# A change to a kernel

A Trainium2 kernel in raw Bass. Each change is traced through the code before it is run; then its result is given, and at the end why.

## The inputs

From the reference program:

~~~python
kernel_name = 'mk_conv_seq_d2_conv_nchw512_r2_0c22c0'
~~~

The reference program's inputs, by name, type and shape:

~~~text
x: float32 [4, 256, 32, 32]
L0_conv_Wb: float32 [256, 256]
L0_conv_Wc: float32 [256, 256]
L0_conv_Wd: float32 [256, 256]
L0_conv_gamma: float32 [1]
L1_conv_gamma: float32 [256]
L1_conv_beta: float32 [256]
L1_conv_wq: float32 [256, 256]
L1_conv_bq: float32 [256]
L1_conv_wk: float32 [256, 256]
L1_conv_bk: float32 [256]
L1_conv_wv: float32 [256, 256]
L1_conv_bv: float32 [256]
L1_conv_wp: float32 [256, 256]
L1_conv_bp: float32 [256]
~~~

## The kernel

This version passes the check below. Parts that the changes do not touch are left out, as marked.

~~~python
from contextlib import ExitStack
import concourse.bass as bass
from concourse import mybir
F32 = mybir.dt.float32
F32R = mybir.dt.float32r
ALU = mybir.AluOpType
ACT = mybir.ActivationFunctionType
AX_X = mybir.AxisListType.X
P = 128
IMAGES = 4
C = 256
KT = C // P
N = 1024
H = 512
NT = N // P
HEADS = 4
HD = C // HEADS
PAIRS = HEADS // 2
GROUP = C // 32
EPS = 1e-5
QSCALE = HD ** -0.5
T0_IMAGE = NT
T1_IMAGE = HEADS * NT
T1_BASE = IMAGES * T0_IMAGE
LAG = 2
FIRST_A = ["a0", "a1", "a2", "a3"]
TAIL0 = ["av0", "t6", "av1", "t7", "y0", "y1", "av2", "next_a0", "av3", "next_a1",
         "y2", "next_a2", "y3", "next_a3"]
TAIL0_LAST = ["av0", "t6", "next_qk0", "av1", "t7", "next_qk1", "y0", "y1", "av2", "next_qk2",
              "av3", "next_qk3", "y2", "next_qk4", "y3", "next_qk5"]
LAYER0 = [n for n in TAIL0 if n not in ("t6", "t7")]
LAYER0_LAST = ["gn0", "gn1"] + [n for n in TAIL0_LAST if n not in ("t6", "t7")]
STEPS1 = {
    0: ["qk6"], 1: ["v0"], 2: ["qk7"], 3: ["v1"], 4: ["v2"], 5: ["v3"],
    6: [("prev_out2", 0, 2)], 7: [("prev_out2", 1, 2)], 8: [("prev_out3", 0, 2)], 9: [("prev_out3", 1, 2)],
    10: ["first_gn0"], 12: ["first_gn1"],
    21: ["next_qk0"], 22: ["out0"], 23: ["next_qk1"], 24: [("out1", 0, 2)],
    25: [("out1", 1, 2), ("next_qk2", 0, 2)], 26: [("next_qk2", 1, 2)], 27: ["next_qk3"],
    29: ["next_qk4"], 30: [("next_qk5", 0, 2)], 31: [("next_qk5", 1, 2)],
}
AV_PARTS = 4
for step in range(T1_IMAGE):
    head_half = (step // AV_PARTS - 1) % 8
    av = ("prev_" if step < AV_PARTS else "") + f"av{head_half}"
    STEPS1.setdefault(step, []).append((av, step % AV_PARTS, AV_PARTS))
STEPS1_ALL = [g for step in range(T1_IMAGE) for g in STEPS1[step]]
LAYER1 = [g if isinstance(g, str) else g[0] for g in STEPS1_ALL if isinstance(g, str) or g[1] == g[2] - 1]
PAIR_ENDS = ["prev_av7", "av1", "av3", "av5"]
EPILOGUE = ["prev_av7", "prev_out2", "prev_out3"]
STEP_EPILOGUE = [("prev_out2", 0, 2), "prev_av7", ("prev_out2", 1, 2), "prev_out3"]
NORM_STEPS0 = [3, 4, 5, 6]
NORM_STEPS1 = [7, 10, 13, 16]
X_HALVES = 2
XT_PARTS = 4
XT_STEPS = [2, 3, 4, 5]
class Plan:
    def __init__(self, names, base, parity, first=False, last=False, ring=True):
        self.names = [n for n in names if not (first and n.startswith("prev_"))
                      and not (last and n.startswith("next_"))
                      and (first or not n.startswith("first_"))]
        self.base, self.parity, self.first, self.last, self.ring = base, parity, first, last, ring
    def has(self, name):
        return name in self.names
    def number(self, name):
        return self.base + self.names.index(name)
    def bank(self, name):
        if not self.ring:
            is_av = [n for n in self.names[self.names.index(name):] if "av" in n]
            if name in is_av or not is_av:
                return int(name[-1]) % 2
            return 1 - int(is_av[0][-1]) % 2
        return (self.parity + self.names.index(name)) % 2
    def before(self, name):
        if self.ring:
            return self.number(name) - 2
        same = [n for n in self.names[:self.names.index(name)] if self.bank(n) == self.bank(name)]
        if same:
            return self.number(same[-1])
        return self.base - (2 if name == "prev_av7" else 1)
    def until(self, name, kinds):
        return sum(n.removeprefix("prev_").removeprefix("next_").removeprefix("first_").startswith(kinds)
                   for n in self.names[:self.names.index(name) + 1])
PLAN_FIRST_A = Plan(FIRST_A, KT, KT)
# ... lines 84 to 90 left out
BASE_EPILOGUE = BASE1_LAST + len(PLAN1_LAST.names)
PLAN_EPILOGUE = Plan(EPILOGUE, BASE_EPILOGUE, BASE_EPILOGUE, ring=False)
def plan0(i, last=False):
    return Plan(LAYER0_LAST if last else LAYER0, BASE0 + len(LAYER0) * i, BASE0)
def plan1(i):
    if isinstance(i, int) and i == 0:
        return PLAN1_FIRST
    if isinstance(i, int) and i == IMAGES - 1:
        return PLAN1_LAST
    return Plan(LAYER1, BASE1_MID + GROUPS1 * (i - 1), BASE1_MID, ring=False)
EXP_CREDIT = 2
TRANS_CREDIT = 4
SPLIT_CREDIT = 2
GROUP_CREDIT = 6
EVAC_CREDIT = 2
FREE_CREDIT = 1
BQ, BK, BV, BP, GNW, GNB, GAMMA = 0, 2, 4, 6, 8, 10, 12
NVEC = 13
GN_SETS = [(0, IMAGES - 1), (IMAGES - 1, IMAGES)]
WEIGHTS = ["b", "c", "d", "q", "k", "v", "p"]
LATER_WEIGHTS = WEIGHTS[2:]
def products(his, los):
    (ah, bh), (al, bl) = his, los
    return [(ah, bh), (al, bh), (ah, bl)]
def build(nc, x, xT, weights, vecs, out):
    y_dram = nc.dram_tensor("y_scratch", (IMAGES, KT, P, N), F32, kind="Internal").ap()
    ctx = ExitStack()
    with ctx:
        def sb(name, shape, dt=F32, scope=ctx):
            return scope.enter_context(nc.sbuf_tensor(name, shape, dt))
        def sem(name):
            return ctx.enter_context(nc.semaphore(name))
# ... lines 123 to 174 left out
        qk = sb("qk", [P, 2, 2, H], F32R)
        v_st = sb("v_st", [P, NT, HEADS, 2, HD], F32R)
        o_sum = sb("o_sum", [P, 2, H])
        o_hi = sb("o_hi", [P, KT, H], F32R)
        o_lo = sb("o_lo", [P, KT, H], F32R)
        y_res = sb("y_res", [P, 2, H])
        scores = ctx.enter_context(nc.psum_tensor("scores", [P, 2, N], F32))
        trans = ctx.enter_context(nc.psum_tensor("trans", [P, 2, H], F32))
        acc = ctx.enter_context(nc.psum_tensor("acc", [P, 2, H], F32))
# ... lines 184 to 221 left out
        o_part = sem("o_part")
        o_high = sem("o_high")
        o_split = sem("o_split")
        yres_loaded = sem("yres_loaded")
        out_stored = sem("out_stored")
        pool_steps = sem("pool_steps")
        CHUNK_DMA = 4 * 16
        QK_IMAGE = 4 * CHUNK_DMA
        def image_groups(step):
            return [g if isinstance(g, str) else g[0] for g in step
                    if isinstance(g, str) or g[1] == g[2] - 1]
        def flat(ap):
            return ap.rearrange("p a b -> p (a b)")
        def pt_block(buf, half_slot, t, h):
            return buf[:, half_slot, 4 * h:4 * h + 4, (t % 4) * P:(t % 4 + 1) * P]
        def xT_part(buf, s):
            n, size = XT_STEPS.index(s), NT // XT_PARTS
            return buf[:, n * size:(n + 1) * size, :].rearrange("p a b -> p (a b)")
        def qk_bias(r):
            return vec[:, BK + r // 4:BK + r // 4 + 1] if r % 4 >= 2 else bq8[:, r // 4:r // 4 + 1]
        block = ctx.enter_context(nc.Block())
        @block.sync
        def _(sp):
# ... lines 245 to 248 left out
            def load_x(i):
                for half in range(X_HALVES):
                    cols = slice(half * H, (half + 1) * H)
                    sp.dma_start(x_raw[:, :, cols], x[i, :, :, cols].rearrange("k p n -> p k n")).then_inc(x_loaded[half], 16)
# ... lines 253 to 256 left out
            def evacuated(plan, name):
                sp.wait_ge(acc_evac, EVAC_CREDIT + plan.number(name) + 1)
            def restack(plan, name):
                r = int(name[-1])
                pair, is_k, half, slot = r // 4, r % 4 >= 2, r % 2, r % 2
                cols = slice(half * H, (half + 1) * H)
                evacuated(plan, name)
                for n in range(2):
                    head, rows = 2 * pair + n, slice(n * HD, (n + 1) * HD)
                    for u in range(2):
                        if is_k:
                            dst, src = k_st[u * HD:(u + 1) * HD, :, head, cols], qk[rows, slot, :, :]
                        else:
                            dst, src = q_st[u * HD:(u + 1) * HD, head, cols], qk[rows, slot, u, :]
                        sp.dma_start(dst.bitcast(F32), src.bitcast(F32)).then_inc(qk_stacked[slot], 16)
            def load_y(i):
                sp.dma_start(y_in[:, :, :, :], y_dram[i].rearrange("k p (a n) -> p k a n", a=2)).then_inc(y_loaded, 16)
# ... lines 274 to 296 left out
            def load_residual(i, half):
                sp.wait_ge(out_stored, FREE_CREDIT + 64 * i + 32 * half)
                for o in range(2):
                    sp.dma_start(y_res[:, o, :], y_dram[i, o, :, half * H:(half + 1) * H]).then_inc(yres_loaded, 16)
            def store(plan, name, i):
                n = int(name[-1])
                evacuated(plan, name)
                sp.dma_start(out[i, n % 2, :, (n // 2) * H:(n // 2 + 1) * H], y_res[:, n % 2, :]).then_inc(out_stored, 16)
            def image1(i):
                plan = plan1(i)
                restack(plan, "qk6")
                if plan.first:
                    sp.wait_ge(y_stored, FREE_CREDIT + IMAGES * 64)
                restack(plan, "qk7")
                if not plan.last:
                    sp.wait_ge(h_split, 4 * i + 4)
                    load_y(i + 1)
                if not plan.first:
                    store(plan, "prev_out2", i - 1)
                    store(plan, "prev_out3", i - 1)
                load_residual(i, 0)
                for name in plan.names:
                    if name.startswith("next_qk"):
                        restack(plan, name)
                    elif name.startswith("out"):
                        store(plan, name, i)
                load_residual(i, 1)
# ... lines 324 to 331 left out
        def _(pool):
            pool.sem_inc(o_split, FREE_CREDIT)
            nc.gpsimd.memset(ident[:, :], 0.0).then_inc(consts_ready, 1)
            nc.gpsimd.memset(gavg[:, :], 1.0 / GROUP).then_inc(consts_ready, 1)
            pool.wait_ge(consts_ready, 2)
            nc.gpsimd.affine_select(out=ident[:, :], in_=ident[:, :], compare_op=ALU.not_equal, fill=1.0,
                                    base=0, pattern=[[-1, P]], channel_multiplier=1).then_inc(consts_ready, 1)
            groups = gavg[:, :].rearrange("p (g c) -> p g c", c=GROUP)
            nc.gpsimd.affine_select(out=groups, in_=groups, compare_op=ALU.is_ge, fill=0.0, base=0,
                                    pattern=[[-GROUP, P // GROUP], [0, GROUP]], channel_multiplier=1).then_inc(consts_ready, 1)
            nc.gpsimd.memset(minus_half[:, :, :], -0.5).then_inc(consts_ready, 1)
            pool.wait_ge(consts_ready, 5)
            nc.gpsimd.affine_select(out=groups, in_=groups, compare_op=ALU.is_ge, fill=0.0, base=GROUP - 1,
                                    pattern=[[GROUP, P // GROUP], [0, GROUP]], channel_multiplier=-1).then_inc(consts_ready, 1)
            def wait_scalar(semaphore, value):
                pool.wait_ge(semaphore, value)
                pool.sem_inc(pool_steps, 1)
            def normalise(t0, t):
                wait_scalar(rsum_ready, t0 + t + 1)
                p = prob[:, t % 2, :]
                nc.gpsimd.tensor_scalar(p, p, rsum[:, t % 2:t % 2 + 1], 1.0, ALU.mult, ALU.mult)\
                    .then_inc(prob_ready, 1)
            def norm_chunk(n, c):
                k, half = c // 2, c % 2
                if c == 0:
                    wait_scalar(y_loaded, 16 * n + 16)
                    wait_scalar(gn_affine, n + 1)
                y = y_in[:, k, half, :]
                nc.gpsimd.tensor_scalar(y, y, gn_now[:, k:k + 1], gn_now[:, KT + k:KT + k + 1],
                                        ALU.mult, ALU.add).then_inc(h_full, 1)
            def norm_chunk_low(n, c):
                k, half = c // 2, c % 2
                pool.wait_ge(h_high, 4 * n + c + 1)
                dst = slice(half * H, (half + 1) * H)
                nc.gpsimd.tensor_tensor(h_lo[:, k, dst], y_in[:, k, half, :], h_hi[:, k, dst].bitcast(F32),
                                        ALU.subtract).then_inc(h_split, 1)
            def norm_root(n):
                images = slice(*GN_SETS[n])
                pool.wait_ge(gn_var_ready, n + 1)
                nc.gpsimd.tensor_tensor(gn_root[:, images, :], gn_var[:, images, :], minus_half[:, images, :],
                                        ALU.pow).then_inc(gn_root_ready, 1)
            def norm_step(n, steps, s, behind):
                if s - behind in steps:
                    norm_chunk_low(n, steps.index(s - behind))
                if s in steps:
                    norm_chunk(n, steps.index(s))
            with pool.Fori(0, IMAGES - 1) as i:
                for t in range(T0_IMAGE):
                    normalise(T0_IMAGE * i, t)
            for t in range(T0_IMAGE):
                if t == 2:
                    norm_root(0)
                normalise(T0_IMAGE * (IMAGES - 1), t)
                norm_step(0, NORM_STEPS0, t, 1)
            normalise(T1_BASE, 0)
            def pair_low(i, j):
                pool.wait_ge(o_high, 4 * i + j // 2 + 1)
                pair = (j // 2) % 2
                nc.gpsimd.tensor_tensor(o_lo[:, pair, :], o_sum[:, pair, :],
                                        o_hi[:, pair, :].bitcast(F32), ALU.subtract).then_inc(o_split, 1)
            def pairs_of(i, step):
                for name in image_groups(step):
                    if name in PAIR_ENDS:
                        pair_low(i - 1 if name == "prev_av7" else i, int(name[-1]))
            def image1(i):
                plan = plan1(i)
                for s in range(T1_IMAGE):
                    if s + 1 < T1_IMAGE or not plan.last:
                        normalise(T1_BASE + T1_IMAGE * i, s + 1)
                    if plan.first and s == 13:
                        norm_root(1)
                    if not plan.last:
                        norm_step(i + 1, NORM_STEPS1, s, 2)
                    if s > 0:
                        pairs_of(i, [g for g in STEPS1[s - 1] if plan.has(g if isinstance(g, str) else g[0])])
            image1(0)
            with pool.Fori(1, IMAGES - 1) as i:
                image1(i)
            image1(IMAGES - 1)
            pairs_of(IMAGES, STEP_EPILOGUE)
        @block.scalar
        def _(act):
            act.sem_inc(exp_ready, EXP_CREDIT)
            def wait_acc(number):
                act.wait_ge(acc_done, GROUP_CREDIT + number + 1)
            def exp(t0, t):
                act.wait_ge(max_ready, t0 + t + 1)
                act.wait_ge(transposed, TRANS_CREDIT + 2 * (t0 + t) - 2)
                nc.scalar.activation(prob[:, t % 2, :], scores[:, t % 2, :], ACT.Exp,
                                     bias=negmax[:, t % 2:t % 2 + 1], scale=1.0,
                                     accum_out=rowsum[:, t % 2:t % 2 + 1]).then_inc(exp_ready, 1)
            def trans_high(t0, t, av_before):
                if t % 4 == 0 and av_before is not None:
                    wait_acc(av_before)
                for h in range(2):
                    act.wait_ge(transposed, TRANS_CREDIT + 2 * (t0 + t) + h + 1)
                    nc.scalar.activation(pt_block(pt_hi, (t // 4) % 2, t, h),
                                         trans[:, h, :].rearrange("p (j n) -> p j n", n=P),
                                         ACT.Copy).then_inc(pt_high, 1)
            def weight_high(w):
                nc.scalar.activation(flat(w_hi[w]), flat(w_raw[w]), ACT.Copy,
                                     scale=QSCALE if w == "q" else 1.0).then_inc(w_high, 1)
            def x_part_high(i, half):
                act.wait_ge(x_loaded[half], 16 * i + 16)
                cols = slice(half * H, (half + 1) * H)
                nc.scalar.activation(x_hi[:, :, cols], x_raw[:, :, cols], ACT.Copy).then_inc(x_high, 1)
            def high(dst, plan, name):
                wait_acc(plan.number(name))
                nc.scalar.activation(dst, acc[:, plan.bank(name), :], ACT.Copy).then_inc(acc_high, 1)
            def a_high(plan, name):
                a = int(name[-1])
                high(a_hi[:, a % 2, (a // 2) * H:(a // 2 + 1) * H], plan, name)
# ... lines 444 to 456 left out
            def chunk_high(plan, name, i):
                r = int(name[-1])
                act.wait_ge(qk_stacked[r % 2], FREE_CREDIT + QK_IMAGE * i + CHUNK_DMA * (r // 2))
                wait_acc(plan.number(name))
                nc.scalar.activation(qk[:, r % 2, 0, :], acc[:, plan.bank(name), :], ACT.Identity,
                                     bias=qk_bias(r), scale=1.0).then_inc(acc_high, 1)
            def norm_chunk_high(n, c):
                k, half = c // 2, c % 2
                act.wait_ge(h_full, 4 * n + c + 1)
                nc.scalar.activation(h_hi[:, k, half * H:(half + 1) * H], y_in[:, k, half, :], ACT.Copy)\
                    .then_inc(h_high, 1)
            def image0(i, last):
                plan, t0 = plan0(i, last), T0_IMAGE * i
                def trans(t):
                    before = BASE0 + len(LAYER0) * (i - 1) + LAYER0.index("av3" if t >= 4 else "av1")
                    trans_high(t0, t, before)
# ... lines 473 to 498 left out
            def values_high(plan, name):
                v = int(name[-1])
                wait_acc(plan.number(name))
                for j in range(2):
                    ins = nc.scalar.activation(
                        v_st[:, 2 * v + j, :, 0, :],
                        acc[:, plan.bank(name), j * C:(j + 1) * C].rearrange("p (h d) -> p h d", d=HD), ACT.Copy)
                ins.then_inc(acc_high, 1)
            def output_rows(plan, name, i):
                j = int(name[-1])
                pair = (j // 2) % 2
                rows = slice((j % 2) * HD, (j % 2 + 1) * HD)
                wait_acc(plan.number(name))
                if j % 2 == 0:
                    act.wait_ge(o_split, FREE_CREDIT + 4 * i + max(j // 2 - 1, 0))
                nc.scalar.activation(o_sum[rows, pair, :], acc[HD:2 * HD, plan.bank(name), :], ACT.Identity,
                                     bias=vec[rows, BV + pair:BV + pair + 1], scale=1.0).then_inc(o_part, 1)
            def pair_high(plan, name, i):
                pair = (int(name[-1]) // 2) % 2
                act.wait_ge(acc_evac, EVAC_CREDIT + plan.number(name) + 1)
                nc.scalar.activation(o_hi[:, pair, :], o_sum[:, pair, :], ACT.Copy).then_inc(o_high, 1)
            def pairs_of(plan, step, i):
                for name in image_groups(step):
                    if plan.has(name) and name in PAIR_ENDS:
                        pair_high(plan, name, i - 1 if name == "prev_av7" else i)
            def evacuate(plan, step, i):
                for name in image_groups(step):
                    if not plan.has(name):
                        continue
                    if name.startswith("next_qk"):
                        chunk_high(plan, name, i + 1)
                    elif name.startswith("qk"):
                        chunk_high(plan, name, i)
                    elif name.startswith("v"):
                        values_high(plan, name)
                    elif name == "prev_av7":
                        output_rows(plan, name, i - 1)
                    elif name.startswith("av"):
                        output_rows(plan, name, i)
            for t in range(LAG):
                exp(T1_BASE, t)
            def image1(i):
                plan, t1 = plan1(i), T1_BASE + T1_IMAGE * i
                for s in range(T1_IMAGE):
                    j = s // 4
                    if j >= 2:
                        before = plan.number(f"av{j - 2}")
                    elif plan.first:
                        before = None
                    elif j == 1:
                        before = plan.number("prev_av7")
                    else:
                        before = plan.base - (LAYER1[::-1].index("av6") + 1)
                    trans_high(t1, s, before)
                    if s + LAG < T1_IMAGE or not plan.last:
                        exp(t1, s + LAG)
                    if not plan.last and s - 1 in NORM_STEPS1:
                        norm_chunk_high(i + 1, NORM_STEPS1.index(s - 1))
                    if s > 0:
                        pairs_of(plan, STEPS1[s - 1], i)
                    evacuate(plan, STEPS1[s], i)
            image1(0)
            with act.Fori(1, IMAGES - 1) as i:
                image1(i)
            image1(IMAGES - 1)
            evacuate(PLAN_EPILOGUE, STEP_EPILOGUE, IMAGES)
            pairs_of(PLAN_EPILOGUE, STEP_EPILOGUE, IMAGES)
        @block.vector
        def _(dve):
            dve.sem_inc(acc_evac, EVAC_CREDIT)
            dve.sem_inc(xT_split, FREE_CREDIT)
            dve.sem_inc(pt_split, SPLIT_CREDIT)
            def row_max(t0, t):
                dve.wait_ge(scores_ready, t0 + t + 1)
                nc.vector.tensor_reduce(negmax[:, t % 2:t % 2 + 1], scores[:, t % 2, :], AX_X, ALU.max,
                                        negate=True).then_inc(max_ready, 1)
            def recip(t0, t):
                dve.wait_ge(exp_ready, EXP_CREDIT + t0 + t + 1)
                nc.vector.reciprocal(rsum[:, t % 2:t % 2 + 1], rowsum[:, t % 2:t % 2 + 1]).then_inc(rsum_ready, 1)
            def trans_low(t0, t):
                for h in range(2):
                    dve.wait_ge(pt_high, 2 * (t0 + t) + h + 1)
                    slot = (t // 4) % 2
                    nc.vector.tensor_tensor(pt_block(pt_lo, slot, t, h),
                                            trans[:, h, :].rearrange("p (j n) -> p j n", n=P),
                                            pt_block(pt_hi, slot, t, h).bitcast(F32),
                                            ALU.subtract).then_inc(pt_split, 1)
            def wait_acc(number):
                dve.wait_ge(acc_done, GROUP_CREDIT + number + 1)
            links = [0]
            def link(instructions):
                for ins in instructions:
                    ins.then_inc(gn_chain, 1)
                links[0] += len(instructions)
                dve.wait_ge(gn_chain, links[0])
            def norm_channels(n):
                first, end = GN_SETS[n]
                for m in range(KT * first, KT * end):
                    nc.vector.bn_aggr(gn_mv[:, m // KT, m % KT, :], y_stats[:, m * 12:(m + 1) * 12])\
                        .then_inc(gn_stats, 1)
            def norm_deviations(n, plan, name="gn0"):
                images = slice(*GN_SETS[n])
                size = GN_SETS[n][1] - GN_SETS[n][0]
                avg = acc[:, plan.bank(name), 0:size * KT * 2].rearrange("p (i k v) -> p i k v", k=KT, v=2)
                wait_acc(plan.number(name))
                nc.vector.tensor_copy(gn_mean[:, images, :], avg[:, :, :, 0]).then_inc(gn_chain, 1)
                links[0] += 1
                nc.vector.tensor_copy(gn_var[:, images, :], avg[:, :, :, 1]).then_inc(acc_evac, 1)
                dve.wait_ge(gn_chain, links[0])
                link([nc.vector.tensor_tensor(gn_dev[:, images, :], gn_mv[:, images, :, 0], gn_mean[:, images, :],
                                              ALU.subtract)])
                nc.vector.tensor_tensor(gn_sqdev[:, images, :], gn_dev[:, images, :], gn_dev[:, images, :],
                                        ALU.mult).then_inc(gn_dev_ready, 1)
            def norm_variance(n, plan, name="gn1"):
                images = slice(*GN_SETS[n])
                size = GN_SETS[n][1] - GN_SETS[n][0]
                dev = acc[:, plan.bank(name), 0:size * KT].rearrange("p (i k) -> p i k", k=KT)
                wait_acc(plan.number(name))
                dve.wait_ge(acc_evac, EVAC_CREDIT + plan.number(name.replace("1", "0")) + 1)
                nc.vector.scalar_tensor_tensor(gn_var[:, images, :], dev, EPS, gn_var[:, images, :],
                                               ALU.add, ALU.add).then_inc(acc_evac, 1)
                dve.wait_ge(acc_evac, EVAC_CREDIT + plan.number(name) + 1)
                dve.sem_inc(gn_var_ready, 1)
            def norm_affine(n):
                first, end = GN_SETS[n]
                dve.wait_ge(gn_root_ready, n + 1)
                images = range(first, end)
                link([nc.vector.tensor_tensor(gn_scale[:, m, 0:KT], gn_root[:, m, :], vec[:, GNW:GNW + KT],
                                              ALU.mult) for m in images])
                link([nc.vector.tensor_tensor(gn_scale[:, m, KT:2 * KT], gn_mean[:, m, :],
                                              gn_scale[:, m, 0:KT], ALU.mult) for m in images])
                link([nc.vector.tensor_tensor(gn_scale[:, m, KT:2 * KT], vec[:, GNB:GNB + KT],
                                              gn_scale[:, m, KT:2 * KT], ALU.subtract) for m in images])
            def norm_next(m):
                nc.vector.tensor_copy(gn_now[:, :], gn_scale[:, m, :]).then_inc(gn_affine, 1)
            def weight_low(w):
                dve.wait_ge(w_high, WEIGHTS.index(w) + 1)
                nc.vector.scalar_tensor_tensor(flat(w_lo[w]), flat(w_raw[w]), QSCALE if w == "q" else 1.0,
                                               flat(w_hi[w]).bitcast(F32), ALU.mult, ALU.subtract).then_inc(w_split, 1)
            def x_part_low(i, half):
                dve.wait_ge(x_high, X_HALVES * i + half + 1)
                cols = slice(half * H, (half + 1) * H)
                nc.vector.tensor_tensor(x_lo[:, :, cols], x_raw[:, :, cols], x_hi[:, :, cols].bitcast(F32),
                                        ALU.subtract).then_inc(x_split, 1)
            def low(lo, hi, plan, name, highs):
                dve.wait_ge(acc_high, highs)
                nc.vector.tensor_tensor(lo, acc[:, plan.bank(name), :], hi.bitcast(F32),
                                        ALU.subtract).then_inc(acc_evac, 1)
            def a_low(plan, name, highs):
                a = int(name[-1])
                cols = slice((a // 2) * H, (a // 2 + 1) * H)
                low(a_lo[:, a % 2, cols], a_hi[:, a % 2, cols], plan, name, highs)
# ... lines 651 to 653 left out
            for ct in range(KT):
                dve.wait_ge(acc_high, ct + 1)
                nc.vector.tensor_tensor(wk_lo[:, ct, :], acc[:, ct, 0:C], wk_hi[:, ct, :].bitcast(F32),
                                        ALU.subtract).then_inc(acc_evac, 1)
            x_part_low(0, 1)
            for n, (name, w) in enumerate(zip(FIRST_A, LATER_WEIGHTS)):
# ... lines 660 to 662 left out
            dve.wait_ge(vec_loaded, 16)
            nc.vector.tensor_scalar(bq8[:, :], vec[:, BQ:BQ + 2], QSCALE, None, ALU.mult).then_inc(w_split, 1)
            HIGH0 = KT + len(FIRST_A)
            KINDS0, KINDS1 = ("a", "qk"), ("v", "qk")
            HIGH_IMAGE0 = plan0(0).until(LAYER0[-1], KINDS0)
            HIGH_LAYER0 = HIGH0 + HIGH_IMAGE0 * (IMAGES - 1) + plan0(IMAGES - 1, True).until(LAYER0_LAST[-1], KINDS0)
            HIGH_IMAGE1 = plan1(1).until(plan1(1).names[-1], KINDS1)
            def chunk_low(plan, name, highs):
                r = int(name[-1])
                dve.wait_ge(acc_high, highs)
                nc.vector.scalar_tensor_tensor(qk[:, r % 2, 1, :], acc[:, plan.bank(name), :], qk_bias(r),
                                               qk[:, r % 2, 0, :].bitcast(F32),
                                               ALU.add, ALU.subtract).then_inc(acc_evac, 1)
            def image0(i, last):
                plan, t0 = plan0(i, last), T0_IMAGE * i
                highs = HIGH0 + HIGH_IMAGE0 * i
                def result(a):
                    if a == 0:
                        dve.wait_ge(res_loaded, 64 * i + 64)
                    wait_acc(plan.number(f"y{a}"))
                    nc.vector.scalar_tensor_tensor(y_out[:, a, :], acc[:, plan.bank(f"y{a}"), :],
                                                   vec[:, GAMMA:GAMMA + 1], y_out[:, a, :],
                                                   ALU.mult, ALU.add).then_inc(acc_evac, 1)
                    dve.wait_ge(acc_evac, EVAC_CREDIT + plan.number(f"y{a}") + 1)
                    col = ((i * KT + a % 2) * 2 + a // 2) * 6
                    nc.vector.bn_stats(y_stats[:, bass.ds(col, 6)], y_out[:, a, :]).then_inc(y_ready, 1)
                if last:
                    dve.wait_ge(y_ready, 4 * (IMAGES - 1))
                    norm_channels(0)
                for s in range(T0_IMAGE):
# ... lines 693 to 697 left out
                    if s in XT_STEPS:
                        dve.wait_ge(xT_high, XT_PARTS * i + XT_STEPS.index(s) + 1)
                        nc.vector.tensor_tensor(xT_part(xT_lo, s), xT_part(xT_raw, s),
                                                xT_part(xT_hi, s).bitcast(F32), ALU.subtract).then_inc(xT_split, 1)
                    if last and s == 0:
                        norm_deviations(0, plan)
# ... lines 704 to 728 left out
            norm_channels(1)
            def values_low(plan, name, highs):
                v = int(name[-1])
                dve.wait_ge(acc_high, highs)
                for j in range(2):
                    ins = nc.vector.tensor_tensor(
                        v_st[:, 2 * v + j, :, 1, :],
                        acc[:, plan.bank(name), j * C:(j + 1) * C].rearrange("p (h d) -> p h d", d=HD),
                        v_st[:, 2 * v + j, :, 0, :].bitcast(F32), ALU.subtract)
                ins.then_inc(acc_evac, 1)
            def output_add(plan, name, i):
                j = int(name[-1])
                pair = (j // 2) % 2
                rows = slice((j % 2) * HD, (j % 2 + 1) * HD)
                dve.wait_ge(o_part, 8 * i + j + 1)
                nc.vector.tensor_tensor(o_sum[rows, pair, :], acc[0:HD, plan.bank(name), :],
                                        o_sum[rows, pair, :], ALU.add).then_inc(acc_evac, 1)
            def result(plan, name, i):
                n = int(name[-1])
                o = n % 2
                wait_acc(plan.number(name))
                dve.wait_ge(yres_loaded, 64 * i + 32 * (n // 2) + 32)
                nc.vector.scalar_tensor_tensor(y_res[:, o, :], acc[:, plan.bank(name), :],
                                               vec[:, BP + o:BP + o + 1], y_res[:, o, :],
                                               ALU.add, ALU.add).then_inc(acc_evac, 1)
            def evacuate(plan, step, i, highs_before):
                for name in image_groups(step):
                    if not plan.has(name):
                        continue
                    highs = highs_before + plan.until(name, KINDS1)
                    if name == "first_gn0":
                        norm_deviations(1, plan, name)
                    elif name == "first_gn1":
                        norm_variance(1, plan, name)
                    elif name.startswith(("next_qk", "qk")):
                        chunk_low(plan, name, highs)
                    elif name.startswith("v"):
                        values_low(plan, name, highs)
                    elif name == "prev_av7":
                        output_add(plan, name, i - 1)
                    elif name.startswith("av"):
                        output_add(plan, name, i)
                    elif name.startswith("prev_out"):
                        result(plan, name, i - 1)
                    else:
                        result(plan, name, i)
            row_max(T1_BASE, 0)
            recip(T1_BASE, 0)
            row_max(T1_BASE, 1)
            def image1(i):
                plan, t1 = plan1(i), T1_BASE + T1_IMAGE * i
                highs = HIGH_LAYER0 + HIGH_IMAGE1 * i
                for s in range(T1_IMAGE):
                    if s + 1 < T1_IMAGE or not plan.last:
                        recip(t1, s + 1)
                    if s + LAG < T1_IMAGE or not plan.last:
                        row_max(t1, s + LAG)
                    trans_low(t1, s)
                    if s == 1 and not plan.last:
                        dve.wait_ge(h_split, 4 * i + 4)
                        norm_next(i + 1)
                    if s == 15 and plan.first:
                        norm_affine(1)
                    evacuate(plan, STEPS1[s], i, highs)
            image1(0)
            with dve.Fori(1, IMAGES - 1) as i:
                image1(i)
            image1(IMAGES - 1)
            evacuate(PLAN_EPILOGUE, STEP_EPILOGUE, IMAGES, 0)
        @block.tensor
        def _(pe):
            pe.sem_inc(transposed, TRANS_CREDIT)
            pe.sem_inc(acc_done, GROUP_CREDIT)
            def run(dst, pairs, starts=True, stops=True):
                for n, (w, m) in enumerate(pairs):
                    ins = nc.tensor.matmul(dst, w, m, start=(starts and n == 0),
                                           stop=(stops and n == len(pairs) - 1))
                return ins
            def bank_free(plan, name):
                pe.wait_ge(acc_evac, EVAC_CREDIT + plan.before(name) + 1)
            def group(plan, name, pairs, cols=slice(0, H), part=0, parts=1):
                if part == 0:
                    bank_free(plan, name)
                size = len(pairs) // parts
                ins = run(acc[:, plan.bank(name), cols], pairs[part * size:(part + 1) * size],
                          part == 0, part == parts - 1)
                if part == parts - 1:
                    ins.then_inc(acc_done, 1)
            def evacuated(number):
                pe.wait_ge(acc_evac, EVAC_CREDIT + number + 1)
            def over_k(w, m):
                return [pair for k in range(KT)
                        for pair in products((w(0, k), m(0, k)), (w(1, k), m(1, k)))]
            def transpose_tile(t0, t):
                pe.wait_ge(prob_ready, t0 + t + 1)
                for h in range(2):
                    pe.wait_ge(pt_split, 2 * (t0 + t) + h + 1)
                    for b in range(4):
                        j = 4 * h + b
                        ins = nc.tensor.transpose(trans[:, h, b * P:(b + 1) * P],
                                                  prob[:, t % 2, j * P:(j + 1) * P], ident[:, :])
                    ins.then_inc(transposed, 1)
# ... lines 831 to 840 left out
            def a_group(plan, name):
                a = int(name[-1])
                group(plan, name, over_k(lambda part, k: abc(part, k, col(a % 2, P)),
                                         lambda part, k: (x_hi, x_lo)[part][:, k, col(a // 2, H)]))
# ... lines 845 to 849 left out
            def chunk(plan, name, part=0, parts=1):
                r = int(name[-1])
                wt = wk if r % 4 >= 2 else wq
                group(plan, name, over_k(lambda part, k: wt(part, k, col(r // 4, P)),
                                         lambda part, k: h_part(part, k, col(r % 2, H))),
                      part=part, parts=parts)
            def norm_group(plan, name, n, src, width):
                first, end = GN_SETS[n]
                rhs = src[:, first:end].rearrange("p i k v -> p (i k v)" if width == 2 else "p i k -> p (i k)")
                group(plan, name, [(gavg[:, :], rhs)], slice(0, (end - first) * KT * width))
            def image0(i, last):
                plan, t0 = plan0(i, last), T0_IMAGE * i
                def scores0(s):
                    pe.wait_ge(exp_ready, t0 + s + 1)
                    for mh in range(2):
                        ins = run(scores[:, s % 2, col(mh, H)],
                                  over_k(lambda part, k: (a_hi, a_lo)[part][:, k, col(s, P)],
                                         lambda part, k: (x_hi, x_lo)[part][:, k, col(mh, H)]))
                    ins.then_inc(scores_ready, 1)
                def values(n):
                    half, ct = n // 2, n % 2
                    if ct == 0:
                        pe.wait_ge(pt_split, SPLIT_CREDIT + 2 * t0 + 8 * (half + 1))
                    group(plan, f"av{n}", [
                        pair for j in range(NT)
                        for pair in products((xT_hi[:, j, col(ct, P)], pt_hi[:, half, j, :]),
                                             (xT_lo[:, j, col(ct, P)], pt_lo[:, half, j, :]))])
                def result(n):
                    if n % 2 == 0:
                        evacuated(plan.number(f"av{n + 1}"))
                    if n == 0:
                        pe.wait_ge(w_split, len(WEIGHTS) + 1)
                    group(plan, f"y{n}", over_k(
                        lambda part, k: wd(part, k, col(n % 2, P)),
                        lambda part, k: (u_hi, u_lo)[part][:, k, :]))
# ... lines 885 to 918 left out
            def project_v(plan, name):
                v = int(name[-1])
                bank_free(plan, name)
                for j in range(2):
                    ins = run(acc[:, plan.bank(name), col(j, C)],
                              over_k(lambda part, k: h_part(part, k, col(2 * v + j, P)),
                                     lambda part, k: wv(part, k, slice(0, C))))
                ins.then_inc(acc_done, 1)
            def values(plan, name, part, parts, t1):
                j = int(name[-1])
                if part == 0:
                    pe.wait_ge(pt_split, SPLIT_CREDIT + 2 * t1 + 8 * (j + 1))
                if name == "av0":
                    evacuated(plan.number(f"v{part}"))
                group(plan, name, [(v_st[:, b, j % 4, :, :].rearrange("p v d -> p (v d)"), src[:, j % 2, b, :])
                                   for b in range(NT) for src in (pt_hi, pt_lo)], part=part, parts=parts)
            def project_out(plan, name, i, part, parts):
                n = int(name[-1])
                if n % 2 == 0:
                    pe.wait_ge(o_split, FREE_CREDIT + 4 * i + n + (1 if part + 1 < parts else 2))
                group(plan, name, over_k(lambda part, k: wp(part, k, col(n % 2, P)),
                                         lambda part, k: (o_hi, o_lo)[part][:, k, :]), part=part, parts=parts)
            def run_groups(plan, step, i, t1):
                for g in step:
                    name, part, parts = g if not isinstance(g, str) else (g, 0, 1)
                    if not plan.has(name):
                        continue
                    if name == "next_qk0":
                        pe.wait_ge(h_split, 4 * i + 8)
                    if name == "first_gn0":
                        pe.wait_ge(gn_stats, KT * IMAGES)
                        norm_group(plan, name, 1, gn_mv, 2)
                    elif name == "first_gn1":
                        pe.wait_ge(gn_dev_ready, 2)
                        norm_group(plan, name, 1, gn_sqdev, 1)
                    elif name.startswith(("next_qk", "qk")):
                        chunk(plan, name, part, parts)
                    elif name == "prev_av7":
                        values(plan, name, part, parts, t1 - T1_IMAGE)
                    elif name.startswith("av"):
                        values(plan, name, part, parts, t1)
                    elif name.startswith("v"):
                        project_v(plan, name)
                    elif name.startswith("prev_out"):
                        project_out(plan, name, i - 1, part, parts)
                    else:
                        project_out(plan, name, i, part, parts)
            def scores1(i, t1, s):
                head, tile = (s // 4) % 4, 4 * (s // 16) + s % 4
                if s in (0, 8):
                    for slot in range(2):
                        pe.wait_ge(qk_stacked[slot], FREE_CREDIT + QK_IMAGE * i + CHUNK_DMA * (2 if s == 0 else 4))
                pe.wait_ge(exp_ready, t1 + s + 1)
                for mh in range(2):
                    ins = run(scores[:, s % 2, col(mh, H)],
                              [(q_st[:, head, col(tile, P)], k_st[:, part, head, col(mh, H)]) for part in range(2)])
                ins.then_inc(scores_ready, 1)
            for t in range(LAG):
                scores1(0, T1_BASE, t)
            def image1(i):
                plan, t1 = plan1(i), T1_BASE + T1_IMAGE * i
                for s in range(T1_IMAGE):
                    if plan.first and s == 0:
                        run_groups(plan, STEPS1[s], i, t1)
                    if s + LAG < T1_IMAGE:
                        scores1(i, t1, s + LAG)
                    elif not plan.last:
                        scores1(i + 1, t1 + T1_IMAGE, s + LAG - T1_IMAGE)
                    transpose_tile(t1, s)
                    if not (plan.first and s == 0):
                        run_groups(plan, STEPS1[s], i, t1)
# ... lines 990 to 994 left out
_IN = {"x": "x", "b": "L0_conv_Wb", "c": "L0_conv_Wc", "d": "L0_conv_Wd", "q": "L1_conv_wq",
       "k": "L1_conv_wk", "v": "L1_conv_wv", "p": "L1_conv_wp"}
def kernel(**inputs):
# ... lines 998 to 1014 left out
    t = {n: nc.dram_tensor(n, a.shape, F32, kind="ExternalInput").ap() for n, a in arrays.items()}
    out = nc.dram_tensor("out_0", (IMAGES, KT, P, N), F32, kind="ExternalOutput").ap()
# ... lines 1017 to 1020 left out
~~~

## The check

Each version is built for the chip and then run in the instruction-level simulator with its race detector on. The run must end, and the outputs must be finite and agree with the reference within bounds. A version can fail by a data race, a semaphore race, a deadlock, NaN or inf, wrong values, a read of memory that it has not written, or a refusal by the build. The simulator fills memory that was never written with NaN and refuses most reads of bytes that still belong to an earlier tile.

## Change 1, to the kernel above

~~~diff
--- before.py
+++ after.py
@@ -31,12 +31,11 @@
 LAYER0 = [n for n in TAIL0 if n not in ("t6", "t7")]
 LAYER0_LAST = ["gn0", "gn1"] + [n for n in TAIL0_LAST if n not in ("t6", "t7")]
 STEPS1 = {
-    0: ["qk6"], 1: ["v0"], 2: ["qk7"], 3: ["v1"], 4: ["v2"], 5: ["v3"],
-    6: [("prev_out2", 0, 2)], 7: [("prev_out2", 1, 2)], 8: [("prev_out3", 0, 2)], 9: [("prev_out3", 1, 2)],
-    10: ["first_gn0"], 12: ["first_gn1"],
-    21: ["next_qk0"], 22: ["out0"], 23: ["next_qk1"], 24: [("out1", 0, 2)],
-    25: [("out1", 1, 2), ("next_qk2", 0, 2)], 26: [("next_qk2", 1, 2)], 27: ["next_qk3"],
-    29: ["next_qk4"], 30: [("next_qk5", 0, 2)], 31: [("next_qk5", 1, 2)],
+    0: ["first_qk6"], 1: ["qk7"], 2: ["v0"], 3: ["v1"], 5: ["v2"], 6: ["v3"],
+    7: [("prev_out2", 0, 2)], 9: [("prev_out2", 1, 2)], 10: [("prev_out3", 0, 2)],
+    11: [("prev_out3", 1, 2)], 13: ["first_gn0"], 15: ["first_gn1"],
+    21: ["next_qk0"], 22: ["out0"], 23: ["next_qk1"], 25: ["next_qk2"], 26: ["next_qk3"],
+    27: ["out1"], 29: ["next_qk4"], 30: ["next_qk5"], 31: ["next_qk6"],
 }
 AV_PARTS = 4
 for step in range(T1_IMAGE):
@@ -46,10 +45,11 @@
 STEPS1_ALL = [g for step in range(T1_IMAGE) for g in STEPS1[step]]
 LAYER1 = [g if isinstance(g, str) else g[0] for g in STEPS1_ALL if isinstance(g, str) or g[1] == g[2] - 1]
 PAIR_ENDS = ["prev_av7", "av1", "av3", "av5"]
+SUM_BEHIND, PAIR_BEHIND = 1, 2
 EPILOGUE = ["prev_av7", "prev_out2", "prev_out3"]
 STEP_EPILOGUE = [("prev_out2", 0, 2), "prev_av7", ("prev_out2", 1, 2), "prev_out3"]
 NORM_STEPS0 = [3, 4, 5, 6]
-NORM_STEPS1 = [7, 10, 13, 16]
+NORM_STEPS1 = [7, 10, 14, 17]
 X_HALVES = 2
 XT_PARTS = 4
 XT_STEPS = [2, 3, 4, 5]
@@ -230,6 +230,13 @@
         def image_groups(step):
             return [g if isinstance(g, str) else g[0] for g in step
                     if isinstance(g, str) or g[1] == g[2] - 1]
+        def head_outputs(step):
+            return [name for name in image_groups(step) if "av" in name]
+        def other_groups(step):
+            return [name for name in image_groups(step) if "av" not in name]
+        def pair_difference(engine, pair):
+            engine.tensor_tensor(o_lo[:, pair, :], o_sum[:, pair, :], o_hi[:, pair, :].bitcast(F32),
+                                 ALU.subtract).then_inc(o_split, 1)
         def flat(ap):
             return ap.rearrange("p a b -> p (a b)")
         def pt_block(buf, half_slot, t, h):
@@ -304,8 +311,8 @@
                 sp.dma_start(out[i, n % 2, :, (n // 2) * H:(n // 2 + 1) * H], y_res[:, n % 2, :]).then_inc(out_stored, 16)
             def image1(i):
                 plan = plan1(i)
-                restack(plan, "qk6")
                 if plan.first:
+                    restack(plan, "first_qk6")
                     sp.wait_ge(y_stored, FREE_CREDIT + IMAGES * 64)
                 restack(plan, "qk7")
                 if not plan.last:
@@ -386,11 +393,9 @@
             normalise(T1_BASE, 0)
             def pair_low(i, j):
                 pool.wait_ge(o_high, 4 * i + j // 2 + 1)
-                pair = (j // 2) % 2
-                nc.gpsimd.tensor_tensor(o_lo[:, pair, :], o_sum[:, pair, :],
-                                        o_hi[:, pair, :].bitcast(F32), ALU.subtract).then_inc(o_split, 1)
-            def pairs_of(i, step):
-                for name in image_groups(step):
+                pair_difference(nc.gpsimd, (j // 2) % 2)
+            def pairs_of(i, names):
+                for name in names:
                     if name in PAIR_ENDS:
                         pair_low(i - 1 if name == "prev_av7" else i, int(name[-1]))
             def image1(i):
@@ -398,17 +403,16 @@
                 for s in range(T1_IMAGE):
                     if s + 1 < T1_IMAGE or not plan.last:
                         normalise(T1_BASE + T1_IMAGE * i, s + 1)
-                    if plan.first and s == 13:
+                    if plan.first and s == 17:
                         norm_root(1)
                     if not plan.last:
                         norm_step(i + 1, NORM_STEPS1, s, 2)
-                    if s > 0:
-                        pairs_of(i, [g for g in STEPS1[s - 1] if plan.has(g if isinstance(g, str) else g[0])])
+                    if s >= PAIR_BEHIND:
+                        pairs_of(i, [name for name in head_outputs(STEPS1[s - PAIR_BEHIND]) if plan.has(name)])
             image1(0)
             with pool.Fori(1, IMAGES - 1) as i:
                 image1(i)
             image1(IMAGES - 1)
-            pairs_of(IMAGES, STEP_EPILOGUE)
         @block.scalar
         def _(act):
             act.sem_inc(exp_ready, EXP_CREDIT)
@@ -521,13 +525,13 @@
                 for name in image_groups(step):
                     if plan.has(name) and name in PAIR_ENDS:
                         pair_high(plan, name, i - 1 if name == "prev_av7" else i)
-            def evacuate(plan, step, i):
-                for name in image_groups(step):
+            def evacuate(plan, names, i):
+                for name in names:
                     if not plan.has(name):
                         continue
                     if name.startswith("next_qk"):
                         chunk_high(plan, name, i + 1)
-                    elif name.startswith("qk"):
+                    elif name.startswith(("qk", "first_qk")):
                         chunk_high(plan, name, i)
                     elif name.startswith("v"):
                         values_high(plan, name)
@@ -549,19 +553,22 @@
                         before = plan.number("prev_av7")
                     else:
                         before = plan.base - (LAYER1[::-1].index("av6") + 1)
+                    if s >= SUM_BEHIND:
+                        evacuate(plan, head_outputs(STEPS1[s - SUM_BEHIND]), i)
                     trans_high(t1, s, before)
                     if s + LAG < T1_IMAGE or not plan.last:
                         exp(t1, s + LAG)
                     if not plan.last and s - 1 in NORM_STEPS1:
                         norm_chunk_high(i + 1, NORM_STEPS1.index(s - 1))
-                    if s > 0:
-                        pairs_of(plan, STEPS1[s - 1], i)
-                    evacuate(plan, STEPS1[s], i)
+                    if s >= PAIR_BEHIND:
+                        pairs_of(plan, STEPS1[s - PAIR_BEHIND], i)
+                    evacuate(plan, other_groups(STEPS1[s]), i)
+                evacuate(plan, head_outputs(STEPS1[T1_IMAGE - 1]), i)
             image1(0)
             with act.Fori(1, IMAGES - 1) as i:
                 image1(i)
             image1(IMAGES - 1)
-            evacuate(PLAN_EPILOGUE, STEP_EPILOGUE, IMAGES)
+            evacuate(PLAN_EPILOGUE, image_groups(STEP_EPILOGUE), IMAGES)
             pairs_of(PLAN_EPILOGUE, STEP_EPILOGUE, IMAGES)
         @block.vector
         def _(dve):
@@ -751,8 +758,8 @@
                 nc.vector.scalar_tensor_tensor(y_res[:, o, :], acc[:, plan.bank(name), :],
                                                vec[:, BP + o:BP + o + 1], y_res[:, o, :],
                                                ALU.add, ALU.add).then_inc(acc_evac, 1)
-            def evacuate(plan, step, i, highs_before):
-                for name in image_groups(step):
+            def evacuate(plan, names, i, highs_before):
+                for name in names:
                     if not plan.has(name):
                         continue
                     highs = highs_before + plan.until(name, KINDS1)
@@ -760,7 +767,7 @@
                         norm_deviations(1, plan, name)
                     elif name == "first_gn1":
                         norm_variance(1, plan, name)
-                    elif name.startswith(("next_qk", "qk")):
+                    elif "qk" in name:
                         chunk_low(plan, name, highs)
                     elif name.startswith("v"):
                         values_low(plan, name, highs)
@@ -777,24 +784,30 @@
             row_max(T1_BASE, 1)
             def image1(i):
                 plan, t1 = plan1(i), T1_BASE + T1_IMAGE * i
-                highs = HIGH_LAYER0 + HIGH_IMAGE1 * i
+                highs = HIGH_LAYER0 + (0 if plan.first else 1 + HIGH_IMAGE1 * i)
                 for s in range(T1_IMAGE):
                     if s + 1 < T1_IMAGE or not plan.last:
                         recip(t1, s + 1)
                     if s + LAG < T1_IMAGE or not plan.last:
                         row_max(t1, s + LAG)
                     trans_low(t1, s)
+                    if s >= SUM_BEHIND:
+                        evacuate(plan, head_outputs(STEPS1[s - SUM_BEHIND]), i, highs)
                     if s == 1 and not plan.last:
                         dve.wait_ge(h_split, 4 * i + 4)
                         norm_next(i + 1)
-                    if s == 15 and plan.first:
+                    if s == 18 and plan.first:
                         norm_affine(1)
-                    evacuate(plan, STEPS1[s], i, highs)
+                    evacuate(plan, other_groups(STEPS1[s]), i, highs)
+                evacuate(plan, head_outputs(STEPS1[T1_IMAGE - 1]), i, highs)
             image1(0)
             with dve.Fori(1, IMAGES - 1) as i:
                 image1(i)
             image1(IMAGES - 1)
-            evacuate(PLAN_EPILOGUE, STEP_EPILOGUE, IMAGES, 0)
+            output_add(PLAN_EPILOGUE, "prev_av7", IMAGES - 1)
+            dve.wait_ge(o_high, 4 * IMAGES)
+            pair_difference(nc.vector, 1)
+            evacuate(PLAN_EPILOGUE, ["prev_out2", "prev_out3"], IMAGES, 0)
         @block.tensor
         def _(pe):
             pe.sem_inc(transposed, TRANS_CREDIT)
@@ -951,7 +964,7 @@
                     elif name == "first_gn1":
                         pe.wait_ge(gn_dev_ready, 2)
                         norm_group(plan, name, 1, gn_sqdev, 1)
-                    elif name.startswith(("next_qk", "qk")):
+                    elif "qk" in name:
                         chunk(plan, name, part, parts)
                     elif name == "prev_av7":
                         values(plan, name, part, parts, t1 - T1_IMAGE)
~~~

### Trace

1. The diff, hunk by hunk.
   - `STEPS1`: `qk6` leaves the running image and becomes `first_qk6` (image 0 only) plus `next_qk6` at step 31. `qk7`, the `v` groups, the `prev_out` parts, `gn`, `out1` and `next_qk2` to `next_qk5` move. This touches `acc` banks and `acc_done`/`acc_evac` numbering.
   - Constants: `SUM_BEHIND, PAIR_BEHIND = 1, 2`; `NORM_STEPS1` becomes `[7, 10, 14, 17]`.
   - Helpers: `head_outputs`, `other_groups`, `pair_difference` (`o_lo`, `o_sum`, `o_hi`, `o_split`).
   - Sync: restack of `first_qk6` only in the first image (`qk_stacked`).
   - Pool: `norm_root(1)` at 17, pair work two steps behind, epilogue pair work dropped.
   - Scalar: `av` evacuations one step later (`o_part`), pair work two steps later (`o_high`).
   - Vector: the same delay (`acc_evac`), a new `highs` base, `norm_affine(1)` at 18, and the epilogue computes the last pair difference.
   - Tensor: dispatch by `"qk" in name`.

2. Counts for `acc_high`. The first plan holds first_qk6, qk7, v0 to v3 and next_qk0 to next_qk6, which is 1+1+4+7 = 13. A middle plan holds 12. `highs = HIGH_LAYER0 + (0 if plan.first else 1 + HIGH_IMAGE1 * i)` gives 13 at i=1, 25 at i=2 and 37 at i=3. `until` strips `first_`, so `first_qk6` counts. The numbers agree.

3. Does the delayed head evacuation break the order of `acc_evac`? Each `av` part is appended last in its step, so a finishing `av` follows its step's other groups in `LAYER1`. The vector stream drains step 3's others, then at s=4 `head_outputs(STEPS1[3])`, then step 4's others. At the end, `head_outputs(STEPS1[T1_IMAGE - 1])` drains av6. Number order is kept.

4. Is `next_qk6` too early for `k_st`? Chunk 6 is k of heads 2 and 3, columns 0 to 511. Image i reads these last for scores step 31, issued at tensor step 29. `next_qk6` is a matmul of step 31, and the restack waits for its `acc_evac`. The Trainium skill's TensorE page says MATMULs complete in program order, so the reads have finished. `next_qk5`, whole at step 30, is q of tiles 4 to 7 of heads 2 and 3, also read last at tensor step 29. Closed by `evacuated(plan, name)` in `restack`.

5. `v_st` reuse: v0 at step 2 overwrites blocks 0 and 1, read by `prev_av7` part 0 at step 0. v1 at step 3 overwrites blocks 2 and 3, read at step 1. Scalar writes only after `wait_acc`, hence after those matmuls. v2 at 5 and v3 at 6 are evacuated before av0 parts 2 and 3 by `evacuated(plan.number(f"v{part}"))`. `h_hi` is rewritten by scalar at s=8, after its own `values_high` for v3 at s=6. No race here.

6. Group norm: `first_gn0` at 13 and `first_gn1` at 15 both finish before av2 (steps 12 to 15), so both take bank 1. `first_gn1` waits for `gn_dev_ready` 2 from vector step 13; pool's `norm_root(1)` at 17 waits for vector step 15; vector's `norm_affine(1)` at 18 waits for pool step 17. Each wait points to an earlier step.

7. Banks across split groups. `bank` picks the bank opposite to the next `av` that finishes after the name. This assumes that a split group starts and ends under one `av`. Does each one? `prev_out3` uses steps 10 and 11, both under av1 (steps 8 to 11). `prev_out2` now uses `7: [("prev_out2", 0, 2)]` and `9: [("prev_out2", 1, 2)]`. At step 7, `head_half = (7 // 4 - 1) % 8 = 0`, part 3: av0. At step 9, `head_half = (9 // 4 - 1) % 8 = 1`: av1. The group crosses a boundary.

8. Trace the middle plan, image 1. `LAYER1` records a tuple only when `g[1] == g[2] - 1`, so the names begin qk7, v0, v1, prev_av7, v2, v3, av0, prev_out2, prev_out3, av1.
   - qk7, v0, v1: the next `av` is prev_av7, so bank 0. prev_av7: bank 1.
   - v2, v3: the next is av0, so bank 1. av0: bank 0.
   - prev_out2: the next is av1, so `1 - 1` = bank 0.

   `before("prev_out2")` takes the last earlier name in bank 0, which is av0. With base b, prev_out2 is number b+7 and av0 is b+6.

9. Now step 7 in the tensor stream. The list is `[("prev_out2", 0, 2), ("av0", 3, 4)]`, because the loop appends `av` with `.append(...)` after the existing entries. `run_groups` therefore enters `project_out` for part 0 first. Its `o_split` wait concerns older pairs; `group` then calls `bank_free` because `part == 0`: `pe.wait_ge(acc_evac, EVAC_CREDIT + plan.before(name) + 1)`, which is 2 + (b+6) + 1 = b+9.

   Who can raise `acc_evac` to b+9? Each group adds one, and the vector engine works in number order. After v3 (number b+5) the value is b+8. The next increment is `output_add` for av0, behind `dve.wait_ge(o_part, 8 * i + j + 1)`. The scalar `output_rows` that supplies it waits through `wait_acc(plan.number(name))` for the `acc_done` of av0. That increment hangs on av0's part 3, which is the very next item of the blocked tensor stream. The cycle is tensor to vector to scalar to tensor.

10. Can a surplus release it? `EVAC_CREDIT` is already in the threshold, and no later group can be evacuated before av0. Image 0 skips `prev_out2` (the `prev_` filter), so the first trip gets past step 7; the `Fori` trip i=1 does not. In the passing code the parts were at steps 6 and 7, finishing before av0 in the names, so the bank was 1 and `before` was v3.

11. Remaining places. `out0` at 22 needs the av3 pair: finished at 19, summed at 20, split at 21. `out1` at 27 reads `o_hi` before av5's last part in the tensor queue, and `pair_high` for av5 waits for that group's `acc_evac`. In the epilogue, `pair_difference(nc.vector, 1)` follows `o_high >= 4 * IMAGES`, with SBUF operands throughout. The first non-`av` group in a middle image waits for `base - 1` = av6, and prev_av7 for `base - 2` = next_qk6; both are right. `BASE1_MID` and `GROUPS1` are in left-out lines; the stall depends on the difference between neighbouring numbers inside one plan.

12. Weighing: steps 2 to 6 and 11 show no earlier fault in image 0. The stall of step 9 lies on every schedule, since it is a tensor-queue wait on work queued behind it. The forecast is a hang in layer 1, image 1, step 7, with `prev_out2` part 0 waiting for the evacuation of the unfinished av0.

Verdict before the run: it deadlocks (chance of passing: 3 in 100).

### Result

The version deadlocked.

~~~text
DeadlockException: Deadlock detected!
simulate(): machine quiescent with 12 timeline(s) still parked — deadlock:
  Core 0: PE waits for DVE, DVE waits for PE.
  The program has branches, so an instruction said to be still to come may never run.
  Core 0: PE is stuck at I-6363 (Matmult, kernel.py:817): acc_evac (Sem127) is 90 and must be >= 91. DVE I-3430 (TensorScalarPtr, kernel.py:680) adds 1 on each pass of its loop, and DVE is stuck in that loop at I-3562; 43 more instructions would add to it.
  Core 0: DVE is stuck at I-3562 (TensorReduce, kernel.py:580): scores_ready (Sem117) is 74 and must be >= 75. PE I-6039 (Matmult, kernel.py:817) adds 1 on each pass of its loop, and PE is stuck in that loop at I-6363; 61 more instructions would add to it.
  Core 0: SP is stuck at I-7997 (FusedRegOps, just before kernel.py:311): acc_evac (Sem127) is 90 and must be >= 92. DVE I-3430 (TensorScalarPtr, kernel.py:680) adds 1 on each pass of its loop, and DVE is stuck in that loop at I-3562; 43 more instructions would add to it.
  Core 0: ACT is stuck at I-8035 (FusedRegOps, just before kernel.py:518): acc_done (Sem125) is 94 and must be >
~~~

## Trying a fix

Step 9 found it. The tensor engine stops at `acc_evac` 90, needing 91: b+8 against b+9, so b is 82. The vector engine, at `scores_ready` 74, needing 75, awaits tensor step 8. Starting `prev_out2` at step 8, after av0's last part, keeps every number and bank.

~~~diff
--- before.py
+++ after.py
@@ -33,5 +33,5 @@
 STEPS1 = {
     0: ["first_qk6"], 1: ["qk7"], 2: ["v0"], 3: ["v1"], 5: ["v2"], 6: ["v3"],
-    7: [("prev_out2", 0, 2)], 9: [("prev_out2", 1, 2)], 10: [("prev_out3", 0, 2)],
+    8: [("prev_out2", 0, 2)], 9: [("prev_out2", 1, 2)], 10: [("prev_out3", 0, 2)],
     11: [("prev_out3", 1, 2)], 13: ["first_gn0"], 15: ["first_gn1"],
     21: ["next_qk0"], 22: ["out0"], 23: ["next_qk1"], 25: ["next_qk2"], 26: ["next_qk3"],
~~~

Both parts now run under av1 in bank 0. The wait for av0 comes after av0 is issued and after the scores and transpose of step 8, which are all that the vector and scalar engines need from tensor step 8 to evacuate av0. `LAYER1` is unchanged, so no count moves. The risk is a fault in the later images or in the epilogue, where the last difference moved to the vector engine; its waits appear ordered. Chance of passing: 88 in 100.

The patched version passed the check.

The patched version passed, which bears out the stop at `prev_out2` part 0 and shows that no second fault in later images or the epilogue fails the check; it was not run on a chip. The patch cures the fault. It gives up the half projection at step 7, which the change placed beside av0's last part. Steps 6 and 7, as in the kernel before the change, would be another place, not tried with this version.

## Why change 1 failed

The deciding rule comes from the code: a split group's number and bank are taken at its last part, but the wait of `bank_free` runs at its first part. Before the change both parts stood at steps 6 and 7, so `prev_out2` ended before av0 in the names, took bank 1, and its `bank_free` waited for `v3`. A chip would hang too (not run), since the wait stands in PE's own program ahead of the work that must release it.

The trace in hindsight. The forecast was right. Step 9 decided it, prepared by steps 7 and 8.

One statement in step 9 is false as a description of the stop: "The cycle is tensor to vector to scalar to tensor". DVE never reaches `output_add` for av0 of image 1. It waits in `row_max` for scores that PE would issue at step 8, so the reported cycle is PE and DVE alone. The chain through the scalar engine would block as well.

The result settles step 12's place, image 1, step 7. The lines that set the base are left out, but the printed counters give it. The patched version passed, so the check found no second fault behind this one. Step 1 is loose on two points that do not bear on the stop. It lists the `v` groups and `next_qk2` to `next_qk5` as moved, but `v1` stays at step 3 and `next_qk4` at step 29. It also puts the scalar engine's pair work "two steps later": that work now runs two steps behind the group's last part, which is one step later than before the change.

To carry over. When parts of a split accumulation group move in a schedule that numbers groups by their last part, check that the wait issued at the first part does not name a group whose own last part is queued later on the same engine.
